# A change to a kernel

A Trainium2 kernel in raw Bass. Each change is traced through the code before it is run; then its result is given, and at the end why.

## The inputs

From the reference program:

~~~python
kernel_name = 'mk_decoder_preln_d4_seqx_r8_8d0b15'
~~~

The reference program's inputs, by name, type and shape:

~~~text
x: float32 [4, 256, 256]
ctx_1024: float32 [4, 256, 128]
fside_BxSx2_0: float32 [4, 256, 2]
L0_attn_W_qkv: float32 [768, 256]
L0_attn_W_out: float32 [256, 256]
L0_xattn_in_proj_w: float32 [256, 128]
L0_xattn_conv_w: float32 [256, 4]
L0_xattn_conv_b: float32 [256]
L0_xattn_x_proj_w: float32 [40, 256]
L0_xattn_dt_proj_w: float32 [256, 8]
L0_xattn_dt_proj_b: float32 [256]
L0_xattn_A_log: float32 [256, 16]
L0_xattn_D: float32 [256]
L0_ffn_gate_w: float32 [16, 256]
L0_ffn_w_gate: float32 [16, 176, 256]
L0_ffn_w_up: float32 [16, 176, 256]
L0_ffn_w_down: float32 [16, 256, 176]
L1_attn_wq: float32 [256, 256]
L1_attn_wk: float32 [256, 256]
L1_attn_wv: float32 [256, 256]
L1_attn_wo: float32 [256, 256]
L1_xattn_in_proj_w: float32 [256, 128]
L1_xattn_conv_w: float32 [256, 1, 4]
L1_xattn_conv_b: float32 [256]
L1_xattn_x_proj_w: float32 [40, 256]
L1_xattn_dt_proj_w: float32 [256, 8]
L1_xattn_dt_proj_b: float32 [256]
L1_xattn_A_log: float32 [256, 16]
L1_xattn_D: float32 [256]
L1_ffn_gate_w: float32 [1024, 256]
L1_ffn_up_w: float32 [1024, 256]
L1_ffn_down_w: float32 [256, 1024]
L2_attn_Wq: float32 [256, 256]
L2_attn_bq: float32 [256]
L2_attn_Wk: float32 [128, 256]
L2_attn_bk: float32 [128]
L2_attn_Wv: float32 [128, 256]
L2_attn_bv: float32 [128]
L2_attn_Wo: float32 [256, 256]
L2_attn_bo: float32 [256]
L2_attn_rand_matrix: float32 [8, 16]
L2_xattn_Wq: float32 [128, 128]
L2_xattn_bq: float32 [128]
L2_xattn_Wk: float32 [128, 128]
L2_xattn_bk: float32 [128]
L2_ffn_gate_w: float32 [8, 256]
L2_ffn_w_gate: float32 [8, 256, 176]
L2_ffn_w_up: float32 [8, 256, 176]
L2_ffn_w_down: float32 [8, 176, 256]
L2_ffn_sw_gate: float32 [256, 704]
L2_ffn_sw_up: float32 [256, 704]
L2_ffn_sw_down: float32 [704, 256]
L2_ffn_shared_gate_w: float32 [256, 1]
L3_attn_W_in: float32 [256, 256]
L3_attn_b_in: float32 [256]
L3_attn_W_decay: float32 [256, 256]
L3_attn_b_decay: float32 [256]
L3_attn_W_gate: float32 [256, 256]
L3_attn_b_gate: float32 [256]
L3_attn_W_out: float32 [256, 256]
L3_attn_b_out: float32 [256]
L3_attn_decay_bias: float32 [256]
L3_xattn_Wq: float32 [256, 256]
L3_xattn_Wkv: float32 [128, 512]
L3_xattn_Wout: float32 [256, 256]
L3_xattn_bout: float32 [256]
L3_ffn_gate_weight: float32 [64, 256]
L3_ffn_gate_up_proj: float32 [64, 192, 256]
L3_ffn_down_proj: float32 [64, 256, 96]
~~~

## The kernel

This version passes the check below. Parts that the changes do not touch are left out, as marked.

~~~python
from contextlib import ExitStack
import numpy as np
import concourse.bass as bass
from concourse import mybir
F32 = mybir.dt.float32
I32 = mybir.dt.int32
U32 = mybir.dt.uint32
BF16 = mybir.dt.bfloat16
F16 = mybir.dt.float16
ALU = mybir.AluOpType
ACT = mybir.ActivationFunctionType
AX_X = mybir.AxisListType.X
P = 128
B, S, D = 4, 256, 256
CTX = 128
T = B * S
TILES = T // P
KD = D // P
# ... lines 19 to 31 left out
        self.sem, self.made, self.turn = sem, 0, None
    def mark(self, ins):
        self.made += 1
        ins.then_inc(self.sem, 1)
    def wait(self, eng):
        eng.wait_ge(self.sem, self.made if self.turn is None else self.turn + self.made)
    def link(self, eng, ins):
        self.mark(ins)
        self.wait(eng)
class Machine:
    def __init__(self, nc, ctx, dram):
        self.nc, self.ctx, self.dram = nc, ctx, dram
# ... lines 44 to 46 left out
        self.hT = self.sb("hT", [P, KD, T])
# ... lines 48 to 51 left out
        self.psum = ctx.enter_context(nc.psum_tensor("psum", [P, 4 * PAIR], F32))
# ... lines 53 to 57 left out
        self.h_ready = self.sem("h_ready")
# ... lines 59 to 64 left out
    def sb(self, name, shape, dt=F32):
        return self.ctx.enter_context(self.nc.sbuf_tensor(name, shape, dt))
    def sem(self, name):
        if self.stage_sems is None:
            return self.ctx.enter_context(self.nc.semaphore(name))
        self.stage_sems += 1
        assert self.stage_sems <= STAGE_SEMS
        return self.ctx.enter_context(self.nc.semaphore(name, num=self.first_stage_sem + self.stage_sems - 1))
    def pair(self, i, rows=P):
# ... lines 74 to 90 left out
    def wait_weights(self, eng, group):
        eng.wait_ge(self.w_loaded[group][0], self.w_loaded[group][1])
# ... lines 93 to 98 left out
        ins = nc.vector.bn_aggr(m.moments[:, t, :], m.stats[:, t, :])
# ... lines 100 to 127 left out
class Jobs:
    def __init__(self, m, label, first, jobs):
        self.m, self.first = m, first
        self.names = [n for n, _ in jobs]
        self.takers = [k for _, k in jobs]
        self.filled = m.sem(label + "_filled")
        self.emptied = {k: m.sem(label + "_emptied_" + k) for k in sorted(set(self.takers))}
    def at(self, name):
        return self.names.index(name)
    def pair(self, name, rows=P):
# ... lines 138 to 147 left out
def project(m, pe, jobs, name, w, rhs, chunks, rows=P, turn=None):
# ... lines 149 to 184 left out
def linear_attention(m, n, j):
# ... lines 186 to 195 left out
    with nc.Block(name="l0_attn") as block:
        @block.sync
        def _(sp):
            m.load_weights(sp, [g for g in reversed(m.w_loaded) if g not in FIRST_WEIGHTS])
        @block.gpsimd
        def _(pool):
            norm_gpsimd(m, pool, n)
# ... lines 203 to 208 stand in the diff
                for i, x in enumerate("qkv"):
                    project(m, pe, jobs, x + str(c), wcols(w, KD * i + c), feature_rhs(m.hT), KD,
                            turn=j if c + i == 0 else None)
# ... lines 212 to 225 left out
        @block.vector
# ... lines 227 to 232 stand in the diff
                for i in range(2):
# ... lines 234 to 241 left out
                o.mark(nc.vector.tensor_tensor_scan(sums[0][:], m.w["carry"][:], r[1][:], 0.0, ALU.mult, ALU.add))
                o.mark(nc.vector.tensor_tensor_scan(sums[1][:], m.w["carry"][:], e[1][:], 0.0, ALU.mult, ALU.add))
# ... lines 244 to 251 left out
def state_space(m, layer, n):
# ... lines 253 to 265 left out
    gate = m.sb(g + "gate", [P, TILES, S])
# ... lines 267 to 270 left out
    SLOTS = 4
    bc = [m.sb(g + f"bc{i}", [P, 2, T]) for i in range(SLOTS)]
    scratch = nc.dram_tensor(g + "scratch", (X_DBL, T), F32).ap()
# ... lines 274 to 281 left out
    GROUPS = N_STATE // SLOTS
    with nc.Block(name=g + "block") as block:
        @block.sync
        def _(sp):
# ... lines 286 to 288 left out
            rows = scratch[DT_RANK:X_DBL, :].rearrange("(a n) t -> n a t", n=N_STATE)
# ... lines 290 to 370 left out
        def _(act):
# ... lines 372 to 399 left out
            with act.Fori(0, GROUPS) as i:
                for s in range(SLOTS):
                    for c in range(KD):
                        act.wait_ge(read_ready, i * (SLOTS * KD) + s * KD + c + 1)
                        at = i * SLOTS + s
# ... lines 405 to 456 left out
def softplus_tail(dve, ops, o, s, sq, p, relu, delta, delta_ready):
# ... lines 458 to 463 left out
    o.link(dve, times(p, 1.0, s, ALU.add, ALU.mult))
# ... lines 465 to 471 stand in the diff
    with eng.Fori(1, groups) as i:
        for s in range(GROUP):
# ... lines 474 to 480 stand in the diff
    K = top
    F = rows * chunks
    PAD = 8 - top
    BLOCKS = -(-((K * T + E * (P - 1)) // P) // GROUP) * GROUP
    GROUPS = BLOCKS // GROUP
    FEWEST = K * T // P // GROUP
    GONE = -2.0
# ... lines 488 to 504 stand in the diff
    turns = sb(tag + "turns", [P, GROUPS])
# ... lines 506 to 538 stand in the diff
    bank = lambda i: m.psum[:, i * 512:(i + 1) * 512]
# ... lines 540 to 546 stand in the diff
    in_ps = [bank(i)[:, 0:2 * F] for i in (2, 3)]
    gT_ps = [bank(i)[0:rows, 0:chunks * P].rearrange("p (c t) -> p c t", t=P) for i in (4, 5)]
# ... lines 549 to 560 stand in the diff
    UNITS = shared * TILES
    if shared:
        assert shared == GROUP
        s_in_ps = [bank(i)[:, 0:2 * F] for i in (0, 1)]
        s_gT_ps = bank(2)[0:rows, 0:chunks * P].rearrange("p (c t) -> p c t", t=P)
        s_y_ps = [bank(i)[:, 0:D] for i in (3, 7)]
        s_in, s_silu, s_gate, s_turned, s_gT, s_down, s_weighed, s_added = (
# ... lines 568 to 574 stand in the diff
            if t == 0:
                pe.wait_ge(in_loaded[e], 16)
# ... lines 577 to 583 stand in the diff
            v = u - 1
# ... lines 585 to 590 left out
        if u >= 2:
            t, e = divmod(u - 2, shared)
            pe.wait_ge(s_gT, u - 1)
            if t == 0:
                pe.wait_ge(down_loaded[e], 16)
# ... lines 596 to 602 stand in the diff
        act.wait_ge(shared_ready, 1)
        for u in range(UNITS + 3):
            if u < UNITS:
                act.wait_ge(s_in, u + 1)
# ... lines 607 to 634 left out
    def group_count(eng):
        eng.wait_ge(lists_ready, 2)
        return eng.value_load(more_turns[0:1, 0:1], min_val=0, max_val=GROUPS - FEWEST) + FEWEST
# ... lines 638 to 673 stand in the diff
            m.wait_weights(pool, "routing")
            if shared:
                shared_gpsimd(pool)
            groups = group_count(pool)
# ... lines 678 to 680 left out
            def next_tokens(i, s, first):
# ... lines 682 to 686 left out
                nc.gpsimd.tensor_copy(token_now[half][:], token_of[:, bass.ds(i * GROUP + s + 1, 2)]).then_inc(token_ready, 1)
            def gather(i, s, first):
                pool.wait_ge(token_ready, i * 2 + (1 + (s + 1) // 2 if s % 2 == 0 else (s + 1) // 2))
                pool.sem_inc(may_gather, 1)
                if not first:
# ... lines 692 to 698 stand in the diff
            for s in range(GROUP):
# ... lines 700 to 705 left out
            for c in range(K):
                if c < K - 1:
                    last = pool.value_load(last_block[0:1, c:c + 1], min_val=0, max_val=BLOCKS - 1)
# ... lines 709 to 719 left out
        def _(pe):
# ... lines 721 to 728 left out
            ins.then_inc(routed_ready, 1)
# ... lines 730 to 736 stand in the diff
                nc.tensor.matmul(counts, lhsT=m.w["ones"][:], rhs=before[:, TILES, :], start=True,
# ... lines 738 to 744 stand in the diff
                pe.wait_ge(tokens_ready, c + 1)
# ... lines 746 to 767 left out
                                       stop=True)
# ... lines 769 to 778 stand in the diff
                        ins = nc.tensor.transpose(xT_ps[s % 2][:, k, :], x[s % GROUP][:, k * P:(k + 1) * P], m.ident[:])
# ... lines 780 to 791 stand in the diff
                    d = s - 2
                    pe.wait_ge(gate_done, base + (d + 1))
                    if not first or d >= 2:
                        pe.wait_ge(gT_ready, base + (d - 1))
                    for c in range(chunks):
                        ins = nc.tensor.transpose(gT_ps[d % 2][:, c, :], gated[d % 2][:, c * rows:(c + 1) * rows],
                                                  m.ident[:])
# ... lines 799 to 816 stand in the diff
                gate = logits[:, :, routed:R].rearrange("p t o -> p (t o)")
                nc.scalar.activation(open_gate[:], gate, ACT.Sigmoid).then_inc(shared_ready, 1)
                shared_scalar(act)
# ... lines 820 to 832 stand in the diff
                    if not first or d >= 2:
                        act.wait_ge(gate_done, base + (d - 1))
                    nc.scalar.activation(silu[d % 2][:], in_ps[d % 2][:, 0:F], ACT.Silu).then_inc(silu_done, 1)
                if not first:
# ... lines 837 to 869 stand in the diff
            dve.wait_ge(exps, 1)
# ... lines 871 to 883 left out
            for t in range(TILES):
                o.link(dve, nc.vector.tensor_tensor(before[:, t + 1, :], before[:, t, :], goes[:, t, :], ALU.add))
# ... lines 886 to 914 stand in the diff
            o.link(dve, nc.vector.tensor_scalar(block_of[:], block_of[:], ROUND, None, ALU.add))
            o.link(dve, nc.vector.tensor_scalar(block_of[:], block_of[:], ROUND, None, ALU.subtract))
            nc.vector.tensor_reduce(latest[:], block_of[:], AX_X, ALU.max).then_inc(latest_ready, 1)
            o.mark(nc.vector.tensor_copy(block16[:], block_of[:]))
            o.link(dve, nc.vector.scalar_tensor_tensor(out=lane16[:], in0=block_of[:], scalar=-float(P), in1=slot[:],
                                                       op0=ALU.mult, op1=ALU.add))
# ... lines 921 to 932 stand in the diff
            nc.vector.tensor_copy(token_of[:, 0:BLOCKS], table).then_inc(table_ready, 1)
            o.link(dve, nc.vector.tensor_copy(slot_index[:], slot[:]))
            dve.wait_ge(latest_turned, 1)
            nc.vector.tensor_reduce(last_block[:], latest_rows.rearrange("o (c p) -> o c p", p=P), AX_X, ALU.max).then_inc(
                last_ready, 1)
            groups = group_count(dve)
            dve.sem_inc(y_ready, 1)
            def step(base, s, first, last):
                if (not first or s >= 2) and (not last or s < 2):
                    d = s - 2
                    dve.wait_ge(g_turned, base + (d + 1))
                    if not first or d >= 2:
                        dve.wait_ge(down_done, base + (d - 1))
                    nc.vector.tensor_copy(gatedT[d % 2][:], gT_ps[d % 2]).then_inc(gT_ready, 1)
                if (not first or s >= 1) and (not last or s < 1):
                    d = s - 1
                    dve.wait_ge(silu_done, base + (d + 1))
                    if not first or d >= 2:
                        dve.wait_ge(g_turned, base + (d - 1))
                    nc.vector.tensor_tensor(gated[d % 2][:], silu[d % 2][:], in_ps[d % 2][:, F:2 * F],
                                            ALU.mult).then_inc(gate_done, 1)
                if not first or s >= 3:
                    d = s - 3
# ... lines 956 to 962 stand in the diff
                if floor is not None:
                    o.link(dve, nc.vector.tensor_scalar(row[:], row[:], floor, None, ALU.max))
# ... lines 965 to 971 stand in the diff
                if c:
                    dve.wait_ge(accumulated, (c - 1) * TILES + t + 1)
# ... lines 974 to 976 left out
def rotate(m, dve, jobs, name, swapped, cos, sin, tmp, out, bias=(None, None)):
    nc, o = m.nc, m.dve_order
    for x, table, t, b in ((name, cos, tmp[0], bias[0]), (swapped, sin, tmp[1], bias[1])):
        jobs.wait_filled(dve, x)
        src = jobs.pair(x).rearrange("p (b s) -> p b s", s=S)
# ... lines 982 to 988 left out
class Attention:
    LAG = 16
    BLOCK = 8
# ... lines 992 to 996 left out
    def __init__(self, m, tag, heads, causal):
# ... lines 998 to 1001 left out
        self.rows = len(self.Q_PARTS) * self.hd
# ... lines 1003 to 1009 left out
        sb, sem = m.sb, lambda s: m.sem(tag + s)
# ... lines 1011 to 1025 left out
        self.scratch = m.nc.dram_tensor(tag + "parts", (2, 3, KD, P, T), BF16).ap()
        self.ident = sb(tag + "ident", [P, P], BF16)
        if causal:
            self.after = sb(tag + "after", [P, P], BF16)
# ... lines 1030 to 1037 left out
        self.loaded = [sem(f"loaded{i}") for i in range(len(self.SPANS))]
        self.neg_loaded = m.neg_sems[tag]
        self.slots = [x for s in range(self.n + 40) for x in self.slots_of(s)]
    def slots_of(self, s):
        n, blocks = self.n, self.n // self.BLOCK
        found = []
# ... lines 1044 to 1055 left out
    def bank(self, i):
        return self.m.psum[:, i * 512:(i + 1) * 512]
# ... lines 1058 to 1081 left out
    def load(self, eng, i, c, x):
        base, tile = (64 * c, 0) if self.sides == 2 else (0, c * self.hpc)
        cols = slice(self.SPANS[i][0] * S, self.SPANS[i][1] * S)
        for r, part in enumerate((self.Q_PARTS, self.K_PARTS)[x]):
            rows = slice(base + r * self.hd, base + (r + 1) * self.hd)
            src = self.scratch[x, part, c].rearrange("(h f) t -> f h t", f=self.hd)
            eng.dma_start(self.packed["qk"[x]][rows, tile:tile + self.hpc, cols], src[:, :, cols]).then_inc(self.loaded[i], 16)
# ... lines 1089 to 1139 left out
        step = self.sides
# ... lines 1141 to 1229 left out
        last = n // self.BLOCK - 1
# ... lines 1231 to 1261 left out
        last = ("outT", B - 1)
# ... lines 1263 to 1311 left out
        tables = [w(x)[:].unsqueeze(1).to_broadcast([P, B, S]) for x in ("cos", "sin")]
# ... lines 1313 to 1315 left out
        tables = [t[:].rearrange("p (b s) -> p b s", s=S) for t in turns]
# ... lines 1317 to 1404 left out
            def turn(i):
                x = ("q", "k")[i % 2] + str(i // 2)
                rotate(m, dve, jobs, x, x + "s", tables[0], tables[1], tmp,
                       a.rotated[i % 2].rearrange("p (b s) -> p b s", s=S))
                dve.sem_inc(a.rot_ready, 1)
# ... lines 1410 to 1436 left out
    chunks = [("q", 0), ("q", 1), ("k", 0)]
# ... lines 1438 to 1449 left out
    weight = [m.pair(3)[:, 0:HPC * HPC].rearrange("p (k q) -> p k q", q=HPC), m.sb(tag + "weight1", [P, HPC, HPC])[:]]
# ... lines 1451 to 1727 left out
                o.link(dve, nc.vector.tensor_tensor(d, d, m.w["carry"][:], ALU.mult))
# ... lines 1729 to 1735 left out
    blocks = x.rearrange("p (b e) -> p b e", e=MX_BLOCK)
# ... lines 1737 to 1739 left out
    blocks = lambda a: a.rearrange("p (b e) -> p b e", e=MX_BLOCK)
    n = x.shape[-1] // MX_BLOCK
    spread = lambda a: a.unsqueeze(2).to_broadcast([P, n, MX_BLOCK])
    o.link(eng, nc.vector.tensor_reduce(scale, blocks(x), AX_X, ALU.max, apply_absolute_value=True))
# ... lines 1744 to 1749 left out
    ins = ops.tensor_tensor(x, x, work, ALU.subtract)
# ... lines 1751 to 1754 left out
def mx_feed_forward(m, n, j):
# ... lines 1756 to 1758 left out
    INNER = 1024
    KI = INNER // P
    natural = {x: m.sb(tag + "nat_" + x, [P, 2 * INNER]) for x in ("gate", "up", "down")}
    gateT, upT = (m.sb(tag + x + "T", [P, KD, INNER]) for x in ("gate", "up"))
# ... lines 1763 to 1767 left out
    silu = m.sb(tag + "silu", [P, INNER])
# ... lines 1769 to 1815 left out
            def turn(t):
                pe.wait_ge(inner_rounded, t + 1)
                if t:
                    pe.wait_ge(innerT_ready, t)
                for f in range(KI):
                    ins = nc.tensor.transpose(m.pair(2)[:, f * P:(f + 1) * P], inner[:, f * P:(f + 1) * P], m.ident[:])
                ins.then_inc(inner_turned, 1)
# ... lines 1823 to 1906 left out
def weights(m):
# ... lines 1908 to 1915 left out
    m.ident = m.w["ident"]
    m.ctxT = m.w["ctxT"]
# ... lines 1918 to 1925 stand in the diff
    "l0f_": [("l0f_router", [P, KD, 16])],
# ... lines 1927 to 1936 left out
             ("l3a_out_b", [P, D])],
# ... lines 1938 to 1954 stand in the diff
            @block.sync
            def _(sp):
                sp.dma_start(m.resid[:], dram["x"]).then_inc(loaded_x, 16)
# ... lines 1958 to 1961 left out
                nc.gpsimd.memset(m.minus_half[:], -0.5)
# ... lines 1963 to 1978 stand in the diff
        j = 0
# ... lines 1980 to 2003 left out
def constants():
    c = {}
    c["ident"] = np.eye(P, dtype=np.float32)
    carry = np.ones((P, T), np.float32)
    carry[:, ::S] = 0
    c["carry"] = carry
    c["iota"] = np.broadcast_to(np.arange(P, dtype=np.float32), (P, P)).copy()
# ... lines 2011 to 2016 stand in the diff
    inv = (np.float32(10000.0) ** (-(np.arange(0, 16, 2, dtype=np.float32) / np.float32(16)))).astype(np.float32)
# ... lines 2018 to 2026 left out
    axis, which = f % 8 // 4, f % 4 // 2
# ... lines 2028 to 2095 left out
    gate = np.concatenate([i["L2_ffn_w_gate"], cut(i["L2_ffn_sw_gate"])])
# ... lines 2097 to 2108 left out
    dram = {n: nc.dram_tensor("in_" + n, a.shape, mybir.dt.from_np(a.dtype), kind="ExternalInput").ap()
            for n, a in arrays.items()}
# ... lines 2111 to 2115 left out
~~~

## The check

Each version is built for the chip and then run in the instruction-level simulator with its race detector on. The run must end, and the outputs must be finite and agree with the reference within bounds. A version can fail by a data race, a semaphore race, a deadlock, NaN or inf, wrong values, a read of memory that it has not written, or a refusal by the build. The simulator fills memory that was never written with NaN and refuses most reads of bytes that still belong to an earlier tile.

## Change 1, to the kernel above

~~~diff
--- before.py
+++ after.py
@@ -203,6 +203,7 @@
         @block.tensor
         def _(pe):
             m.wait_weights(pe, "consts")
+            m.wait_weights(pe, "spans")
             norm_tensor(m, pe, n)
             m.wait_weights(pe, "l0_attn")
             for c in range(KD):
@@ -227,6 +228,7 @@
         def _(dve):
             o = m.dve_order
             norm_vector(m, dve, n)
+            m.wait_weights(dve, "spans")
             m.wait_weights(dve, "consts")
             for c in range(KD):
                 dve.wait_ge(jobs.emptied["scalar"], 2 * c + 2)
@@ -465,7 +467,9 @@
     times(p, 2.0, relu, ALU.mult, ALU.add, out=delta).then_inc(delta_ready, 1)
 ROUTED_BY = 9
 GROUP = 4
-BACKS = 3 * TILES
+BACKS_OF = {"l0f_": 3 * TILES, "l2f_": 2 * TILES, "l3f_": 2 * TILES}
+EXPERTS_PER_WORD = 64
+EVERY_EXPERT = sum(EXPERTS_PER_WORD ** k for k in range(GROUP))
 def by_steps(eng, groups, step, lag):
     for s in range(GROUP):
         step(0, s, True, False)
@@ -474,7 +478,7 @@
             step(i * GROUP, s, False, False)
     for s in range(lag):
         step(groups * GROUP, s, False, True)
-def experts(m, n, j, tag, routed, top, rows, chunks, ahead, shared=0, normalize=False, floor=None):
+def experts(m, n, j, tag, routed, top, rows, chunks, shared=0, normalize=False, floor=None):
     nc = m.nc
     E = routed
     R = routed + (1 if shared else 0)
@@ -488,17 +492,18 @@
     sb, sem = m.sb, lambda s: m.sem(tag + s)
     router, iota, token = m.w[tag + "router"], m.w["iota"], m.w["token"]
     ring = lambda name, shape, count, dt=F32: [sb(tag + f"{name}{i}", shape, dt) for i in range(count)]
-    combine = sb(tag + "combine", [P, TILES, E])
     probs = sb(tag + "probs", [P, TILES, routed + PAD])
-    rest = sb(tag + "rest", [P, TILES, routed + PAD])
+    combine = probs
+    spare = sb(tag + "spare", [P, (3 * TILES + 1) * (routed + PAD)]) if shared else m.hT[:].rearrange("p k t -> p (k t)")
+    W = routed + PAD
+    rest = spare[:, 0:TILES * W].rearrange("p (t e) -> p t e", e=W)
+    goes = spare[:, TILES * W:TILES * (W + E)].rearrange("p (t e) -> p t e", e=E)
+    before = spare[:, TILES * (W + E):TILES * (W + 2 * E) + E].rearrange("p (t e) -> p t e", e=E)
+    over = spare[:, TILES * (W + E):TILES * (W + 2 * E)].rearrange("p (e t) -> p e t", t=TILES)
+    slots = spare[:, TILES * (W + E):TILES * (W + 2 * E)].rearrange("p (t e) -> p t e", e=E)
     best = sb(tag + "best", [P, TILES, 8])
     row = sb(tag + "row", [P, TILES])
-    goes = sb(tag + "goes", [P, TILES, E])
-    before = sb(tag + "before", [P, TILES + 1, E])
     number = sb(tag + "number", [P, TILES, E])
-    slots = sb(tag + "slots", [P, TILES, E])
-    picked = [sb(tag + f"picked{i}", [P, TILES, E]) for i in range(2)]
-    over = sb(tag + "over", [P, E, TILES])
     blocks, ends, starts = (sb(tag + s, [P, E]) for s in ("blocks", "ends", "starts"))
     limits = sb(tag + "limits", [P, TILES])
     earlier = sb(tag + "earlier", [P, TILES])
@@ -506,33 +511,37 @@
     slot, weight, block_of = (sb(tag + s, [P, K, TILES]) for s in ("slot", "weight", "block_of"))
     slot_index = sb(tag + "slot_index", [P, K, TILES], U32)
     owner, groups_f = sb(tag + "owner", [P, 1]), sb(tag + "groups_f", [P, 1])
-    owners_diag = sb(tag + "owners_diag", [P, P])
-    owners = sb(tag + "owners", [1, P], I32)
+    words = sb(tag + "words", [1, 2, GROUPS + 1], I32)
     more_turns = sb(tag + "more_turns", [1, 1], I32)
     latest = sb(tag + "latest", [P, K])
     last_block = sb(tag + "last_block", [1, K], I32)
-    counting = sb(tag + "counting", [P, P, TILES], F16)
     block16, lane16 = (sb(tag + s, [P, K, TILES], F16) for s in ("block16", "lane16"))
     number16 = sb(tag + "number16", [P, TILES], F16)
-    lane_hot = ring("lane_hot", [P, P, TILES], 2, F16)
-    block_hot = ring("block_hot", [P, BLOCKS, TILES], 2, F16)
+    tables = sb(tag + "tables", [P, max((3 * P + 2 * BLOCKS) * TILES, 2 * (2 * GROUP + 2) * D)], F16)
+    lane_hot = [tables[:, i * P * TILES:(i + 1) * P * TILES].rearrange("p (l t) -> p l t", t=TILES) for i in range(2)]
+    block_hot = [tables[:, (2 * P + i * BLOCKS) * TILES:(2 * P + (i + 1) * BLOCKS) * TILES].rearrange("p (b t) -> p b t", t=TILES)
+                 for i in range(2)]
+    counting = tables[:, (2 * P + 2 * BLOCKS) * TILES:(3 * P + 2 * BLOCKS) * TILES].rearrange("p (l t) -> p l t", t=TILES)
+    picked = [tables[:, i * P * TILES:i * P * TILES + 2 * TILES * E].bitcast(F32).rearrange("p (t e) -> p t e", e=E)
+              for i in range(2)]
     token_of = sb(tag + "token_of", [P, BLOCKS + 2], U32)
     token_now = ring("token_now", [P, 2], 2, U32)
     open_gate = sb(tag + "open_gate", [P, TILES]) if shared else None
     shared_y = ring("shared_y", [P, D], 2) if shared else None
     up = ring("up", [P, F], 2) if shared else None
-    x = ring("x", [P, D], GROUP)
-    xT = ring("xT", [P, KD, P], 2)
-    w_in = sb(tag + "w_in", [P, ahead, KD, 2 * F])
-    w_down = sb(tag + "w_down", [rows, ahead, chunks, D])
-    place = lambda b: b & (ahead - 1)
-    shared_place = lambda e: ahead - shared + e
+    x, y = ([tables[:, 2 * i * D:2 * (i + 1) * D].bitcast(F32) for i in range(k * GROUP, (k + 1) * GROUP)] for k in range(2))
+    xT = [tables[:, 2 * (2 * GROUP + i) * D:2 * (2 * GROUP + i + 1) * D].bitcast(F32).rearrange("p (k t) -> p k t", t=P)
+          for i in range(2)]
+    w_in = sb(tag + "w_in", [P, routed + shared, KD, 2 * F])
+    w_down = sb(tag + "w_down", [rows, routed + shared, chunks, D])
+    any_rows = w_in[:].rearrange("p e c x -> p (e c x)")[:, 0:GROUP * D].rearrange("p (b d) -> p b d", d=D)
     silu = ring("silu", [P, F], 2)
     gated = ring("gated", [P, F], 2)
     gatedT = ring("gatedT", [rows, chunks, P], 2)
-    y = ring("y", [P, D], GROUP)
     hT_rows = m.hT[:].rearrange("p k (t d) -> p (k t) d", d=D)
-    back = [b[:] for b in ring("back", [P, D], TILES)] + [b[:, t, :] for b in (m.h, hT_rows) for t in range(TILES)]
+    BACKS = BACKS_OF[tag]
+    back = [b[:, t, :] for b in (m.h, hT_rows) for t in range(TILES)] + [
+        b[:] for b in ring("back", [P, D], BACKS - 2 * TILES)]
     h_rows = nc.dram_tensor(tag + "h_rows", (T, D), F32).ap()
     y_rows = nc.dram_tensor(tag + "y_rows", (BLOCKS * P, D), F32).ap()
     y_groups = y_rows.rearrange("(g b p) d -> g b p d", b=GROUP, p=P)
@@ -540,7 +549,7 @@
     logits = bank(4)[:, 0:TILES * R].rearrange("p (t e) -> p t e", e=R)
     rank = bank(5)[:, 0:TILES * E]
     counts = bank(6)[:, 0:E]
-    owner_row = bank(6)[:, 0:P]
+    owner_words = m.psum[0:1, 6 * 512:6 * 512 + 2 * (GROUPS + 1)].rearrange("o (i g) -> o i g", g=GROUPS + 1)
     table = bank(4)[:, 0:BLOCKS]
     latest_rows = m.psum[0:1, 5 * 512:5 * 512 + K * P]
     xT_ps = [bank(i)[:, 0:D].rearrange("p (k t) -> p k t", t=P) for i in (0, 1)]
@@ -549,12 +558,12 @@
     y_ps = [bank(i)[:, 0:D] for i in (6, 7)]
     (routed_ready, less_max, exps, shared_ready, goes_ready, counted, owner_ready, owners_filled, lists_ready,
      lanes_ready, tokens_ready, tabled, table_ready, h_stored, token_ready, x_turned, xT_ready,
-     in_done, silu_done, gate_done, g_turned, gT_ready, down_done, y_ready, filled, may_gather, may_load,
+     in_done, silu_done, gate_done, g_turned, gT_ready, down_done, y_ready, there, filled, may_gather, there_for,
      accumulated, latest_ready, latest_turned, last_ready) = (
         sem(s) for s in ("logits", "less_max", "exps", "shared", "goes", "counted", "owner", "owners_filled",
                          "lists", "lanes", "tokens", "tabled", "table", "h_stored", "token", "x_turned",
-                         "xT", "in_done", "silu", "gate", "g_turned", "gT", "down_done", "y", "filled",
-                         "may_gather", "may_load", "accumulated", "latest", "latest_turned", "last"))
+                         "xT", "in_done", "silu", "gate", "g_turned", "gT", "down_done", "y", "there", "filled",
+                         "may_gather", "there_for", "accumulated", "latest", "latest_turned", "last"))
     in_loaded, down_loaded, y_stored = (
         [sem(f"{s}{i}") for i in range(GROUP)] for s in ("in_loaded", "down_loaded", "y_stored"))
     x_loaded, back_loaded = m.gather_sems[tag]
@@ -568,7 +577,7 @@
             sem(s) for s in ("s_in", "s_silu", "s_gate", "s_turned", "s_gT", "s_down", "s_weighed", "s_added"))
     EARLIER = 16 if shared else 0
     def source(name, e):
-        return m.dram[tag + name][bass.ds(e, 1)].rearrange("o p x -> (o p) x")
+        return m.dram[tag + name][e]
     def shared_tensor(pe, u):
         if u < UNITS:
             t, e = divmod(u, shared)
@@ -577,7 +586,7 @@
             if u >= 2:
                 pe.wait_ge(s_silu, u - 1)
             for k in range(KD):
-                ins = nc.tensor.matmul(s_in_ps[u % 2], lhsT=m.hT[:, k, t * P:(t + 1) * P], rhs=w_in[:, shared_place(e), k, :],
+                ins = nc.tensor.matmul(s_in_ps[u % 2], lhsT=m.hT[:, k, t * P:(t + 1) * P], rhs=w_in[:, routed + e, k, :],
                                        start=(k == 0), stop=(k == KD - 1))
             ins.then_inc(s_in, 1)
         if 1 <= u <= UNITS:
@@ -596,7 +605,7 @@
             if e == 0 and t >= 2:
                 pe.wait_ge(s_weighed, t - 1)
             for c in range(chunks):
-                ins = nc.tensor.matmul(s_y_ps[t % 2], lhsT=gatedT[u % 2][:, c, :], rhs=w_down[:, shared_place(e), c, :],
+                ins = nc.tensor.matmul(s_y_ps[t % 2], lhsT=gatedT[u % 2][:, c, :], rhs=w_down[:, routed + e, c, :],
                                        start=(e == 0 and c == 0), stop=(e == shared - 1 and c == chunks - 1))
             ins.then_inc(s_down, 1)
     def shared_scalar(act):
@@ -638,36 +647,30 @@
     with nc.Block(name=tag + "block") as block:
         @block.sync
         def _(sp):
+            def load(e, k):
+                sp.dma_start(w_in[:, e, :, :].rearrange("p c x -> p (c x)"), source("w_in", e)).then_inc(in_loaded[k], 16)
+                sp.dma_start(w_down[:, e, :, :].rearrange("p c x -> p (c x)"), source("w_down", e)).then_inc(down_loaded[k], 16)
+            def arrived(e):
+                done = e // GROUP * 16 + 16 + EARLIER
+                sp.wait_ge(in_loaded[e % GROUP], done)
+                sp.wait_ge(down_loaded[e % GROUP], done)
+                sp.sem_inc(there, 1)
             for e in range(shared):
-                at = shared_place(e)
-                sp.dma_start(w_in[:, at, :, :].rearrange("p c x -> p (c x)"), source("w_in", routed + e)).then_inc(in_loaded[e], 16)
-                sp.dma_start(w_down[:, at, :, :].rearrange("p c x -> p (c x)"), source("w_down", routed + e)).then_inc(
-                    down_loaded[e], 16)
-            sp.wait_ge(m.h_ready, TILES * (n + 1))
-            sp.dma_start(h_rows.rearrange("(t p) d -> p t d", p=P), m.h[:]).then_inc(h_stored, 16)
-            with sp.Fori(FEWEST, GROUPS) as i:
-                sp.dma_start(y_groups[bass.ds(i, 1)].rearrange("o b p d -> p (o b) d"),
-                             m.h[:, 0:GROUP, :]).then_inc(filled, 16)
+                load(routed + e, e)
+            for e in range(E):
+                if e >= GROUP:
+                    arrived(e - GROUP)
+                elif shared:
+                    sp.wait_ge(in_loaded[e], EARLIER)
+                    sp.wait_ge(down_loaded[e], EARLIER)
+                load(e, e % GROUP)
+            for e in range(E - GROUP, E):
+                arrived(e)
+            sp.sem_inc(filled, 16)
             groups = group_count(sp)
-            def step(base, s, first, last):
-                e = sp.value_load(owners[0:1, bass.ds(base + s, 1)], min_val=0, max_val=E - 1)
-                for w, name, used, loaded in ((w_in, "w_in", in_done, in_loaded), (w_down, "w_down", down_done, down_loaded)):
-                    if first and shared and base + s >= ahead - shared:
-                        sp.wait_ge(s_in if w is w_in else s_down, UNITS - shared + s + 1)
-                    if not first:
-                        sp.wait_ge(used, base + (s - ahead + 1))
-                        sp.sem_inc(may_load, 1)
-                    if not first or base or shared:
-                        sp.wait_ge(loaded[s], base * (16 // GROUP) + (16 if shared else 0))
-                    sp.sem_inc(may_load, 1)
-                    sp.dma_start(w[:, bass.ds(place(base + s), 1), :, :].rearrange("p o c x -> p (o c x)"), source(name, e)).then_inc(
-                        loaded[s], 16)
-            for g in range(ahead // GROUP):
-                for s in range(GROUP):
-                    step(g * GROUP, s, True, False)
-            with sp.Fori(ahead // GROUP, groups) as i:
-                for s in range(GROUP):
-                    step(i * GROUP, s, False, False)
+            with sp.Fori(groups, GROUPS) as i:
+                sp.dma_start(y_groups[bass.ds(i, 1)].rearrange("o b p d -> p (o b) d"), any_rows).then_inc(filled, 16)
+            sp.wait_ge(filled, (GROUPS - groups) * 16 + 16)
         @block.gpsimd
         def _(pool):
             norm_gpsimd(m, pool, n)
@@ -692,7 +695,7 @@
                     pool.wait_ge(x_turned, i * GROUP + (s - GROUP + 1))
                     pool.sem_inc(may_gather, 1)
                 nc.gpsimd.indirect_dma_start(
-                    x[s][:], None, h_rows, bass.IndirectOffsetOnAxis(ap=token_now[s // 2][:, s % 2:s % 2 + 1], axis=0)).then_inc(
+                    x[s], None, h_rows, bass.IndirectOffsetOnAxis(ap=token_now[s // 2][:, s % 2:s % 2 + 1], axis=0)).then_inc(
                         x_loaded[s], 16)
                 if s % 2:
                     next_tokens(i, s, first)
@@ -730,7 +733,7 @@
             m.wait_weights(pe, "routing")
             def count():
                 pe.wait_ge(goes_ready, 1)
-                nc.tensor.matmul(rank, lhsT=m.w["earlier"][:], rhs=goes[:].rearrange("p t e -> p (t e)"),
+                nc.tensor.matmul(rank, lhsT=m.w["earlier"][:], rhs=goes.rearrange("p t e -> p (t e)"),
                                  start=True, stop=False)
                 nc.tensor.matmul(rank, lhsT=m.w["ones"][:], rhs=before[:, 0:TILES, :].rearrange("p t e -> p (t e)"),
                                  start=False, stop=True)
@@ -738,7 +741,7 @@
                                  stop=True).then_inc(counted, 1)
             def list_owners():
                 pe.wait_ge(owner_ready, 1)
-                nc.tensor.matmul(owner_row, lhsT=m.w["ones"][:], rhs=owners_diag[:], start=True,
+                nc.tensor.matmul(owner_words, lhsT=owner[:], rhs=m.w["packing"][:, :, 0:GROUPS + 1], start=True,
                                  stop=True).then_inc(owners_filled, 1)
             def list_tokens(c):
                 pe.wait_ge(lanes_ready, c + 1)
@@ -769,10 +772,15 @@
             ins.then_inc(latest_turned, 1)
             groups = group_count(pe)
             pe.wait_ge(table_ready, 1)
-            def step(base, s, first, last):
-                turn = lambda d: base * (16 // GROUP) + ((s - d) // GROUP + 1) * 16 + (EARLIER if d else 0)
+            def experts_of(i):
+                found = []
+                for k in range(2):
+                    word = pe.value_load(words[0:1, k, bass.ds(i, 1)], min_val=0, max_val=(E - 1) * EVERY_EXPERT)
+                    found.append([(word >> 6 * s) & (E - 1) for s in range(GROUP)])
+                return found
+            def step(base, s, first, last, owners):
                 if not last:
-                    pe.wait_ge(x_loaded[s % GROUP], turn(0))
+                    pe.wait_ge(x_loaded[s % GROUP], base * (16 // GROUP) + (s // GROUP + 1) * 16)
                     if not first or s >= 2:
                         pe.wait_ge(xT_ready, base + (s - 1))
                     for k in range(KD):
@@ -780,12 +788,14 @@
                     ins.then_inc(x_turned, 1)
                 if (not first or s >= 1) and (not last or s < 1):
                     d = s - 1
+                    e = owners[0][s]
+                    pe.wait_ge(there, e + 1)
+                    pe.sem_inc(there_for, 1)
                     pe.wait_ge(xT_ready, base + (d + 1))
-                    pe.wait_ge(in_loaded[d % GROUP], turn(1))
                     if not first or d >= 2:
                         pe.wait_ge(gate_done, base + (d - 1))
                     for k in range(KD):
-                        ins = nc.tensor.matmul(in_ps[d % 2], lhsT=xT[d % 2][:, k, :], rhs=w_in[:, bass.ds(place(base + d), 1), k, :].rearrange("p o x -> p (o x)"),
+                        ins = nc.tensor.matmul(in_ps[d % 2], lhsT=xT[d % 2][:, k, :], rhs=w_in[:, bass.ds(e, 1), k, :].rearrange("p o x -> p (o x)"),
                                                start=(k == 0), stop=(k == KD - 1))
                     ins.then_inc(in_done, 1)
                 if (not first or s >= 2) and (not last or s < 2):
@@ -799,18 +809,29 @@
                     ins.then_inc(g_turned, 1)
                 if not first or s >= 3:
                     d = s - 3
+                    e = owners[1][s]
                     pe.wait_ge(gT_ready, base + (d + 1))
-                    pe.wait_ge(down_loaded[d % GROUP], turn(3))
                     if not first or d >= 2:
                         pe.wait_ge(y_ready, base + d)
                     for c in range(chunks):
-                        ins = nc.tensor.matmul(y_ps[d % 2], lhsT=gatedT[d % 2][:, c, :], rhs=w_down[:, bass.ds(place(base + d), 1), c, :].rearrange("p o x -> p (o x)"),
+                        ins = nc.tensor.matmul(y_ps[d % 2], lhsT=gatedT[d % 2][:, c, :], rhs=w_down[:, bass.ds(e, 1), c, :].rearrange("p o x -> p (o x)"),
                                                start=(c == 0), stop=(c == chunks - 1))
                     ins.then_inc(down_done, 1)
-            by_steps(pe, groups, step, 3)
+            owners = experts_of(0)
+            for s in range(GROUP):
+                step(0, s, True, False, owners)
+            with pe.Fori(1, groups) as i:
+                owners = experts_of(i)
+                for s in range(GROUP):
+                    step(i * GROUP, s, False, False, owners)
+            owners = experts_of(groups)
+            for s in range(3):
+                step(groups * GROUP, s, False, True, owners)
         @block.scalar
         def _(act):
             norm_scalar(m, act, j)
+            act.wait_ge(m.h_ready, TILES * (n + 1))
+            act.dma_start(h_rows.rearrange("(t p) d -> p t d", p=P), m.h[:]).then_inc(h_stored, 16)
             act.wait_ge(less_max, 1)
             nc.scalar.activation(probs[:, :, 0:routed], probs[:, :, 0:routed], ACT.Exp).then_inc(exps, 1)
             if shared:
@@ -820,13 +841,12 @@
             for s in range(GROUP):
                 act.sem_inc(y_stored[s], 16)
             groups = group_count(act)
-            act.wait_ge(filled, (GROUPS - FEWEST) * 16)
             def step(base, s, first, last):
                 if not last:
                     act.wait_ge(x_turned, base + (s + 1))
                     if not first or s >= 2:
                         act.wait_ge(in_done, base + (s - 1))
-                    nc.scalar.activation(xT[s % 2][:], xT_ps[s % 2], ACT.Copy).then_inc(xT_ready, 1)
+                    nc.scalar.activation(xT[s % 2], xT_ps[s % 2], ACT.Copy).then_inc(xT_ready, 1)
                 if (not first or s >= 1) and (not last or s < 1):
                     d = s - 1
                     act.wait_ge(in_done, base + (d + 1))
@@ -837,33 +857,33 @@
                     d = s - 4
                     act.wait_ge(y_ready, base + (d + 2))
                     dst = y_rows.rearrange("(b p) d -> b p d", p=P)[bass.ds(base + d, 1)].rearrange("o p d -> (o p) d")
-                    act.dma_start(dst, y[d % GROUP][:]).then_inc(y_stored[d % GROUP], 16)
+                    act.dma_start(dst, y[d % GROUP]).then_inc(y_stored[d % GROUP], 16)
             by_steps(act, groups, step, 4)
         @block.vector
         def _(dve):
             o = m.dve_order
             def pick(src, dst):
                 for c in range(K):
-                    o.mark(nc.vector.scalar_tensor_tensor(out=picked[c % 2][:], in0=number[:], scalar=float(c + 1),
-                                                          in1=src[:], op0=ALU.is_equal, op1=ALU.mult))
+                    o.mark(nc.vector.scalar_tensor_tensor(out=picked[c % 2], in0=number[:], scalar=float(c + 1),
+                                                          in1=src, op0=ALU.is_equal, op1=ALU.mult))
                     if c:
                         dve.wait_ge(o.sem, o.made - 1)
-                        o.mark(nc.vector.tensor_reduce(dst[:, c - 1, :], picked[(c - 1) % 2][:], AX_X, ALU.add))
+                        o.mark(nc.vector.tensor_reduce(dst[:, c - 1, :], picked[(c - 1) % 2], AX_X, ALU.add))
                         o.wait(dve)
                 o.wait(dve)
-                o.link(dve, nc.vector.tensor_reduce(dst[:, K - 1, :], picked[(K - 1) % 2][:], AX_X, ALU.add))
+                o.link(dve, nc.vector.tensor_reduce(dst[:, K - 1, :], picked[(K - 1) % 2], AX_X, ALU.add))
             norm_vector(m, dve, n)
             m.wait_weights(dve, "routing")
             m.wait_weights(dve, "consts")
             o.mark(nc.vector.memset(probs[:, :, routed:], -1.0))
-            o.mark(nc.vector.memset(before[:, 0, :], 0.0))
             o.mark(nc.vector.memset(token_of[:, BLOCKS:], 0.0))
-            o.mark(nc.vector.tensor_copy(counting[:], iota[:].unsqueeze(2).to_broadcast([P, P, TILES])))
+            o.mark(nc.vector.tensor_copy(counting, iota[:].unsqueeze(2).to_broadcast([P, P, TILES])))
             o.mark(nc.vector.tensor_copy(number16[:], token[:]))
             o.mark(nc.vector.tensor_scalar(limits[:], iota[:, 0:TILES], float(P), None, ALU.mult))
             o.mark(nc.vector.tensor_scalar(earlier[:], iota[:, 0:TILES], float(K), None, ALU.mult))
             o.mark(nc.vector.tensor_scalar(turns[:], iota[:, 0:GROUPS], float(GROUP), None, ALU.mult))
             dve.wait_ge(routed_ready, 1)
+            o.mark(nc.vector.memset(before[:, 0, :], 0.0))
             o.link(dve, nc.vector.tensor_reduce(row[:], logits[:, :, 0:routed], AX_X, ALU.max))
             nc.vector.tensor_tensor(probs[:, :, 0:routed], logits[:, :, 0:routed],
                                     row[:].unsqueeze(2).to_broadcast([P, TILES, routed]), ALU.subtract).then_inc(less_max, 1)
@@ -886,29 +906,28 @@
             dve.sem_inc(goes_ready, 1)
             o.link(dve, nc.vector.tensor_tensor(combine[:, :, 0:routed], probs[:, :, 0:routed], goes[:, :, 0:routed],
                                                 ALU.mult))
-            flat = lambda a: a[:].rearrange("p t e -> p (t e)")
-            o.link(dve, nc.vector.tensor_tensor_scan(flat(number), flat(goes), flat(goes), 0.0, ALU.add, ALU.max))
+            flat = lambda a: a.rearrange("p t e -> p (t e)")
+            o.link(dve, nc.vector.tensor_tensor_scan(flat(number[:]), flat(goes), flat(goes), 0.0, ALU.add, ALU.max))
             o.link(dve, nc.vector.tensor_tensor(number[:], number[:], earlier[:].unsqueeze(2).to_broadcast([P, TILES, E]),
                                                 ALU.subtract))
-            o.link(dve, nc.vector.tensor_tensor(number[:], number[:], goes[:], ALU.mult))
+            o.link(dve, nc.vector.tensor_tensor(number[:], number[:], goes, ALU.mult))
             dve.wait_ge(counted, 1)
-            o.link(dve, nc.vector.tensor_tensor(over[:], counts.unsqueeze(2).to_broadcast([P, E, TILES]),
+            o.link(dve, nc.vector.tensor_tensor(over, counts.unsqueeze(2).to_broadcast([P, E, TILES]),
                                                 limits[:].unsqueeze(1).to_broadcast([P, E, TILES]), ALU.is_gt))
-            o.link(dve, nc.vector.tensor_reduce(blocks[:], over[:], AX_X, ALU.add))
+            o.link(dve, nc.vector.tensor_reduce(blocks[:], over, AX_X, ALU.add))
             o.link(dve, nc.vector.tensor_tensor_scan(ends[:], blocks[:], blocks[:], 0.0, ALU.add, ALU.max))
             o.link(dve, nc.vector.tensor_scalar(starts[:], ends[:], token[:, 0:1], None, ALU.is_le))
             o.link(dve, nc.vector.tensor_reduce(owner[:], starts[:], AX_X, ALU.add))
-            o.link(dve, nc.vector.tensor_scalar(owner[:], owner[:], float(E - 1), None, ALU.min))
-            nc.vector.tensor_scalar(owners_diag[:], m.ident[:], owner[:, 0:1], None, ALU.mult).then_inc(owner_ready, 1)
+            nc.vector.tensor_scalar(owner[:], owner[:], float(E - 1), None, ALU.min).then_inc(owner_ready, 1)
             o.link(dve, nc.vector.tensor_scalar(turns[:], turns[:], ends[:, E - 1:E], None, ALU.is_lt))
             o.link(dve, nc.vector.tensor_reduce(groups_f[:], turns[:], AX_X, ALU.add))
             o.link(dve, nc.vector.tensor_scalar(more_turns[:, 0:1], groups_f[0:1, :], float(FEWEST), None, ALU.subtract))
             dve.sem_inc(lists_ready, 1)
             dve.wait_ge(owners_filled, 1)
-            nc.vector.tensor_copy(owners[:], owner_row[0:1, :]).then_inc(lists_ready, 1)
+            nc.vector.tensor_copy(words[:], owner_words).then_inc(lists_ready, 1)
             o.link(dve, nc.vector.tensor_tensor(starts[:], ends[:], blocks[:], ALU.subtract))
             o.link(dve, nc.vector.tensor_scalar(starts[:], starts[:], float(P), None, ALU.mult))
-            o.link(dve, nc.vector.tensor_tensor(slots[:], rank.rearrange("p (t e) -> p t e", e=E),
+            o.link(dve, nc.vector.tensor_tensor(slots, rank.rearrange("p (t e) -> p t e", e=E),
                                                 starts[:].unsqueeze(1).to_broadcast([P, TILES, E]), ALU.add))
             pick(slots, slot)
             o.link(dve, nc.vector.tensor_scalar(block_of[:], slot[:], 1.0 / P, -(P - 1) / (2.0 * P), ALU.mult, ALU.add))
@@ -921,12 +940,12 @@
             for c in range(K):
                 if c >= 2:
                     dve.wait_ge(tabled, c - 1)
-                o.mark(nc.vector.tensor_tensor(block_hot[c % 2][:], counting[:, 0:BLOCKS, :],
+                o.mark(nc.vector.tensor_tensor(block_hot[c % 2], counting[:, 0:BLOCKS, :],
                                                block16[:, c, :].unsqueeze(1).to_broadcast([P, BLOCKS, TILES]), ALU.is_equal))
-                nc.vector.tensor_tensor(lane_hot[c % 2][:], counting[:], lane16[:, c, :].unsqueeze(1).to_broadcast([P, P, TILES]),
+                nc.vector.tensor_tensor(lane_hot[c % 2], counting, lane16[:, c, :].unsqueeze(1).to_broadcast([P, P, TILES]),
                                         ALU.is_equal).then_inc(lanes_ready, 1)
                 dve.wait_ge(o.sem, o.made)
-                nc.vector.tensor_tensor(block_hot[c % 2][:], block_hot[c % 2][:],
+                nc.vector.tensor_tensor(block_hot[c % 2], block_hot[c % 2],
                                         number16[:].unsqueeze(1).to_broadcast([P, BLOCKS, TILES]), ALU.mult).then_inc(
                                             tokens_ready, 1)
             dve.wait_ge(tabled, K)
@@ -956,7 +975,7 @@
                     dve.wait_ge(down_done, base + (d + 1))
                     if not first:
                         dve.wait_ge(y_stored[d % GROUP], base * (16 // GROUP) + (d // GROUP + 1) * 16)
-                    nc.vector.tensor_copy(y[d % GROUP][:], y_ps[d % 2]).then_inc(y_ready, 1)
+                    nc.vector.tensor_copy(y[d % GROUP], y_ps[d % 2]).then_inc(y_ready, 1)
             by_steps(dve, groups, step, 3)
             if normalize:
                 o.link(dve, nc.vector.tensor_reduce(row[:], combine[:, :, 0:routed], AX_X, ALU.add))
@@ -965,7 +984,7 @@
                 o.link(dve, nc.vector.reciprocal(row[:], row[:]))
                 o.link(dve, nc.vector.tensor_tensor(combine[:, :, 0:routed], combine[:, :, 0:routed],
                                                     row[:].unsqueeze(2).to_broadcast([P, TILES, routed]), ALU.mult))
-            pick(combine, weight)
+            pick(combine[:, :, 0:E], weight)
             for q in range(K * TILES):
                 c, t = divmod(q, TILES)
                 dve.wait_ge(back_loaded[q % BACKS], q // BACKS * 16 + 16)
@@ -1918,8 +1937,10 @@
 SSM_WEIGHTS = (("in", [P, D]), ("conv", [P, KD, D_CONV]), ("conv_b", [P, KD]), ("x", [P, KD, X_DBL]),
                ("dt", [DT_RANK, D]), ("dt_b", [P, KD]), ("a", [P, KD, N_STATE]), ("d", [P, KD]))
 WEIGHTS = {
-    "consts": [("ident", [P, P]), ("carry", [P, T]), ("ctxT", [P, T])],
-    "routing": [("iota", [P, P]), ("token", [P, TILES]), ("earlier", [P, P]), ("ones", [P, P])],
+    "consts": [("ident", [P, P])],
+    "spans": [("carry", [P, T]), ("ctxT", [P, T])],
+    "routing": [("iota", [P, P]), ("token", [P, TILES]), ("earlier", [P, P]), ("ones", [P, P]),
+                ("packing", [P, 2, P // GROUP + 1])],
     "l0_attn": [("l0_qkv", [P, KD, 3 * D]), ("l0_out", [P, KD, D])],
     "l0s_": [("l0s_" + name, shape) for name, shape in SSM_WEIGHTS],
     "l1s_": [("l1s_" + name, shape) for name, shape in SSM_WEIGHTS],
@@ -1938,17 +1959,17 @@
     "l3x_": [("l3x_q", [P, KD, 2 * D]), ("l3x_k", [P, 1, 2 * D]), ("l3x_v", [P, 1, D]), ("l3x_o", [P, KD, D]),
              ("l3x_o_b", [P, D]), ("l3x_freq", [2, P]), ("l3x_pos", [2, T])],
 }
-WEIGHT_ORDER = [(12, "consts"), (12, "routing"), (12, "l3f_"), (10, "l3x_"), (9, "l3a_"), (8, "l2f_"), (7, "l2x_"),
+WEIGHT_ORDER = [(12, "consts"), (12, "routing"), (12, "l3f_"), (10, "spans"), (10, "l3x_"), (9, "l3a_"), (8, "l2f_"), (7, "l2x_"),
                 (6, "l2a_"), (4, "l1s_"), (3, "l1a_"), (2, "l0f_"), (1, "l0s_"), (0, "l0_attn")]
-FIRST_WEIGHTS = ("consts", "l0_attn")
+FIRST_WEIGHTS = ("consts", "spans", "l0_attn")
 def decoder(nc, dram, out):
     with ExitStack() as ctx:
         m = Machine(nc, ctx, dram)
         weights(m)
         loaded_x = m.sem("loaded_x")
         m.gather_sems = {tag: ([m.sem(tag + f"x_loaded{i}") for i in range(GROUP)],
-                               [m.sem(tag + f"back_loaded{i}") for i in range(min(BACKS, top * TILES))])
-                         for tag, top in (("l0f_", 6), ("l2f_", 2), ("l3f_", 4))}
+                               [m.sem(tag + f"back_loaded{i}") for i in range(backs)])
+                         for tag, backs in BACKS_OF.items()}
         m.neg_sems = {tag: [m.sem(tag + f"neg_loaded{i}") for i in range(2)] for tag in ("l1a_", "l3x_")}
         stored = m.sem("stored")
         with nc.Block(name="load_x") as block:
@@ -1963,16 +1984,16 @@
         stages = [
             lambda n, j: linear_attention(m, n, j),
             lambda n, j: state_space(m, 0, n),
-            lambda n, j: experts(m, n, j, "l0f_", routed=16, top=6, rows=88, chunks=2, ahead=16),
+            lambda n, j: experts(m, n, j, "l0f_", routed=16, top=6, rows=88, chunks=2),
             lambda n, j: softmax_attention(m, n, j, "l1a_", heads=16, causal=True),
             lambda n, j: state_space(m, 1, n),
             lambda n, j: mx_feed_forward(m, n, j),
             lambda n, j: feature_attention(m, n, j),
             lambda n, j: context_mixing(m, n, j),
-            lambda n, j: experts(m, n, j, "l2f_", routed=8, top=2, rows=88, chunks=2, ahead=16, shared=4, normalize=True),
+            lambda n, j: experts(m, n, j, "l2f_", routed=8, top=2, rows=88, chunks=2, shared=4, normalize=True),
             lambda n, j: gated_recurrence(m, n, j),
             lambda n, j: softmax_attention(m, n, j, "l3x_", heads=32, causal=False),
-            lambda n, j: experts(m, n, j, "l3f_", routed=64, top=4, rows=96, chunks=1, ahead=32, normalize=True, floor=1e-12),
+            lambda n, j: experts(m, n, j, "l3f_", routed=64, top=4, rows=96, chunks=1, normalize=True, floor=1e-12),
         ]
         first = nc.free_semaphores[0]
         m.first_stage_sem = first
@@ -2011,6 +2032,12 @@
     c["token"] = (np.arange(P)[:, None] + P * np.arange(TILES)[None, :]).astype(np.float32)
     c["earlier"] = np.triu(np.ones((P, P), np.float32), 1)
     c["ones"] = np.ones((P, P), np.float32)
+    c["packing"] = np.zeros((P, 2, P // GROUP + 1), np.float32)
+    for i, ahead in enumerate((1, 3)):
+        for b in range(P):
+            word, digit = divmod(b + ahead, GROUP)
+            if word <= P // GROUP:
+                c["packing"][b, i, word] = EXPERTS_PER_WORD ** digit
     f = np.arange(P)
     c["causal"] = np.where(np.arange(P)[None, :] > np.arange(P)[:, None], np.float32(-1e30), np.float32(0))
     step = np.arange(S, dtype=np.float32)
~~~

### Trace

1. Hunks in order.
 - Stage 0: PE and DVE wait for group "spans".
 - `BACKS` becomes per tag (24/16/16). `EVERY_EXPERT` = 1+64+4096+262144 = 266305. `ahead` goes.
 - `combine = probs`. `rest`, `goes`, `before`, `over`, `slots` become views of `spare` (`m.hT` when nothing is shared).
 - `owners` and `owners_diag` become `words`, through PSUM bank 6.
 - `lane_hot`, `block_hot`, `counting`, `picked`, `x`, `y`, `xT` become views of `tables`.
 - `w_in`/`w_down` hold every expert. `back` starts with `m.h`, then hT rows.
 - Semaphores: `there` and `there_for` replace `may_load`.
 - SP loads experts statically and fills only groups from `groups` up. PE decodes owners from `words`. ACT stores `h_rows` and drops its `filled` wait.
 - DVE: a memset moves, view syntax changes. Constants: "packing", "spans".

2. Stage 0. DVE's two `tensor_tensor_scan` calls read `m.w["carry"]` after `m.wait_weights(dve, "spans")`. `FIRST_WEIGHTS` names spans; its loading line is left out. Spans have life number 10, the l3x stage, so ctxT and carry outlive the printed readers.

3. Does `spare` fit hT? hT has 2*1024 = 2048 floats. For l3f E = 64, W = 68: `before` ends at 8*(68+128)+64 = 1632. For l0f: 8*(18+32)+16 = 416. For l2f the private size is (25)*(8+6) = 350, against 8*(14+16)+8 = 248. `before` gets exactly TILES+1 rows.

4. Is hT overwritten while the router still reads it? The memset of `before[:, 0, :]` now follows `dve.wait_ge(routed_ready, 1)`, and `rest` and `goes` also come after logits are used. `over` covers `before` rows 0..7 and is written after `counted`, which the last counting matmul raises; the Trainium skill's TensorE page says matmuls complete in program order, so the two rank matmuls are done too. `slots` overwrites `over` only after the linked reduce into `blocks`. With shared experts hT stays whole, because `spare` is private.

5. `combine = probs`: the product writes columns 0:routed in place after `goes` exists. The pad of -1 lies outside `0:E`, and the last pick slices `combine[:, :, 0:E]`. `number` stays a separate tile, so that pick still has its key.

6. `tables`, l3f: BLOCKS = ceil((4096+8128)/128) = 96, GROUPS 24. In F16 elements: lane_hot 0..2047, block_hot 2048..3583, counting 3584..4607, total max(4608, 5120) = 5120. x 0..2047, y 2048..4095, xT 4096..5119. picked[0] is 0..1023 and picked[1] 1024..2047, which fits since 2*8*64 = 1024. Byte offsets are multiples of 4.
 - First pick writes lane_hot space, before lane_hot is made; counting is outside it.
 - x gathers need `token_of`, whose copy raises `table_ready` after `dve.wait_ge(tabled, K)`; PE has then read all tables. Pool's wait itself is in left-out lines. xT follows x through `x_turned`, and y is written by DVE later still.
 - The last pick overwrites x[0..3] only after DVE's last `down_done` wait, downstream of every transpose of x.

7. `words`: b lands in word (b+ahead)//4, digit (b+ahead)%4. At step i, s with d = s-1, block 4i+s-1 is word i digit s for ahead 1; d = s-3 matches ahead 3. First trip s=3: block 0 from `owners[1][3]`, correct. Middle trip i=5, s=0: block 19, (19+1)=20, word 5 digit 0, correct. Epilogue reads word `groups` <= GROUPS, inside GROUPS+1. Largest word 63*266305 = 16777215, below 2^24, so fp32 holds it. E is 16, 8 or 64, so `& (E-1)` is exact. Bank 6's `counts` was read before `owner_ready`, and `y_ps` writes come after PE's `lists_ready` wait.

8. Loading. Can two DMAs share one `in_loaded[k]` in flight? `load(e)` follows `arrived(e-4)`, which waits for both sums. Unshared e=5: load(1) gives 16, wait 16, then load(5) to 32; arrived(5) waits 32. Shared: 16 first, wait 16, then 32. e=63: 15*16+16 = 256, met by 16 loads. `there` rises in expert order, so `there >= e+1` covers both weights, and the later down matmul is in the same queue. SP's fill needs `lists_ready`, independent of PE's loop, so no cycle.

9. Fill. SP writes groups `groups..GROUPS-1`; ACT writes blocks below `groups*4`: disjoint. `any_rows` reads 1024 floats of already arrived experts. Count, for `groups` below GROUPS: 16 + 16 per trip equals the SP wait. Does Pool's row gather meet unfilled or in-flight groups? The old ACT wait ordered fill before every y store; that chain is gone. Slots name only owned blocks, all under `groups*4`, stored by ACT under `y_stored`, so indexed rows are written. Pool's wait lines are left out; whether any of them names `filled` cannot be seen.

10. `back`: column 0 now goes to `m.h`, read earlier by the `h_rows` store, whose completion feeds the x gathers. Column 1 goes to hT, whose router views died with `pick(slots, slot)`. l3f: q=16 reuses buffer 0; `back_loaded` sum is then 32, matching q // BACKS, and 16 semaphores exist.

11. Space for l3f, bytes per partition: w_in 98304, w_down 65536, tables 10240, resid/h/hT 24576 (resid taken as [P, TILES, D]), ident and routing 2344, router 512, printed routing tiles (probs 2176, number 2048 and small ones) about 6340, token and silu/gated/gatedT rings about 2968. Sum about 210820 of some 212992 usable. About 2 KiB remains for unprinted machine tiles, so the total cannot be closed. Stage semaphores grow by one against an unseen `STAGE_SEMS`.

12. Weighing: no printed line breaks order, range or value. The riskiest new access is the reuse of `tables` bytes by x, closed by `dve.wait_ge(tabled, K)` before `table_ready`. The leftover risk is the build's space in l3f first, then the loosened fill. The forecast is a pass.

Verdict before the run: it passes the check (chance of passing: 66 in 100).

### Result

The version was refused by the build.

~~~text
negative_wait: it waits on a semaphore against a negative constant, or a register that may be negative, for which a chip waits for ever: leave such a wait out: ['SP_tmp_1047', 'SP_tmp_12179', 'SP_tmp_6858']
loaded_wait: it waits on a semaphore against a value that is loaded from memory and that nothing bounds; a chip waits for ever on a negative one: load it with value_load(min_val=, max_val=), which asserts them, or wait against max(value, 0): ['SP_tmp_1047', 'SP_tmp_12179', 'SP_tmp_6858']
~~~

## Trying a fix

Both parts of the message name the same three SP registers, likely one for each of the three expert stages. SP's only printed wait with a register value is the new `sp.wait_ge(filled, (GROUPS - groups) * 16 + 16)`; the waits in `arrived` are constants. `groups` is a loaded value plus `FEWEST`. With the asserted maximum the wait value is at least 16, but the check evidently does not carry the bound through the subtraction. PE, ACT and DVE wait against `groups * GROUP` plus a constant, and are not named. The repair has to await every fill without subtracting a loaded value. Adding 16 for each group from `FEWEST` to `groups` makes the total constant: 16 + (GROUPS - groups) * 16 + (groups - FEWEST) * 16. Loading the complement instead would need another tile and DVE work. No other printed wait subtracts `groups`.

~~~diff
--- before.py
+++ after.py
@@ -671,5 +671,7 @@
             with sp.Fori(groups, GROUPS) as i:
                 sp.dma_start(y_groups[bass.ds(i, 1)].rearrange("o b p d -> p (o b) d"), any_rows).then_inc(filled, 16)
-            sp.wait_ge(filled, (GROUPS - groups) * 16 + 16)
+            with sp.Fori(FEWEST, groups) as i:
+                sp.sem_inc(filled, 16)
+            sp.wait_ge(filled, (GROUPS - FEWEST) * 16 + 16)
         @block.gpsimd
         def _(pool):
~~~

The wait becomes a constant: 80, 48 and 272 for l0f, l2f and l3f. With `groups` above FEWEST and below GROUPS, it is reached only when all fill DMAs have landed, so no increment is left uncounted. No tile or semaphore is added. What remains is a fault that the refusal hid, above all l3f's space or the fill's order against Pool's reads, so a pass is likely but not sure. Chance of passing: 77 in 100.

The patched version passed the check.

The run confirms that the build accepts the constant wait and that the simulator finds no second fault; the patched version was not run on a chip. The patch removes the refusal: no loaded value stands in SP's wait. SP still waits for the same fills at the same point, so no part of the change is given up. Within the limits that `value_load` asserts, the refused wait was already against 16 or more, so it did not hold the endless wait that the message warns of. The patch therefore only quiets the check. It was also not true that the repair had to avoid subtracting a loaded value: the message itself also allows a wait against `max(value, 0)`, which was not tried here. How the check lost the bound stays unproven. No other printed wait needs mending.

## Why change 1 failed

The deciding rule comes from the message: a semaphore wait may not use a loaded value that the check cannot see to be non-negative, even where the arithmetic keeps it positive. Before change 1, the static `sp.Fori(FEWEST, GROUPS)` and `act.wait_ge(filled, (GROUPS - FEWEST) * 16)` protected these lines: the number of fills and the threshold were both constants.

On a chip. The build refuses this version, so no program exists and nothing reaches a chip.

The trace in hindsight. Step 9 fell short. It held the line, "equals the SP wait", and checked only that the increments sum to the threshold. It assumed that a threshold which is right at run time is one that the builder accepts, and never asked what kind of value it is. The diff shows it: `act.wait_ge(filled, (GROUPS - FEWEST) * 16)`, a constant, gives way to a wait on a loaded register, and the register is subtracted. Other printed register waits, such as `base + (s - 1)` or `there, e + 1`, keep the loop count, the loaded group count or the masked value with a plus sign instead.

Step 12 therefore ranked space and the fill's order as the leftover risks and missed the refusal. The patched version leaves both as change 1 made them: it adds no tile, and ACT's stores still do not wait for the fill. It passed, so neither was a fault in the check.

To carry over. When a change turns a constant semaphore threshold into one computed from a loaded register, check that the expression shows its own lower bound, by its form or by `max(value, 0)`; subtracting the loaded value from a constant can be refused even where `value_load` limits make it positive.
